# A change to a kernel

A Trainium2 kernel in raw Bass. Each change is traced through the code before it is run; then its result is given, and at the end why.

## The inputs

The reference program's inputs, by name, type and shape:

~~~text
x: float32 [3125, 128]
src: int32 [100000]
dst: int32 [100000]
edge_type_8: int32 [100000]
edge_weight1: float32 [100000, 1]
L0_gnn_W1l: float32 [128, 128]
L0_gnn_b1: float32 [128]
L0_gnn_W1r: float32 [128, 128]
L0_gnn_W2l: float32 [128, 128]
L0_gnn_b2: float32 [128]
L0_gnn_W2r: float32 [128, 128]
L1_gnn_q_w0: float32 [128, 128]
L1_gnn_q_b0: float32 [128]
L1_gnn_k_w0: float32 [128, 128]
L1_gnn_k_b0: float32 [128]
L1_gnn_v_w0: float32 [128, 128]
L1_gnn_v_b0: float32 [128]
L1_gnn_s_w0: float32 [128, 128]
L1_gnn_s_b0: float32 [128]
L1_gnn_q_w1: float32 [128, 128]
L1_gnn_q_b1: float32 [128]
L1_gnn_k_w1: float32 [128, 128]
L1_gnn_k_b1: float32 [128]
L1_gnn_v_w1: float32 [128, 128]
L1_gnn_v_b1: float32 [128]
L1_gnn_s_w1: float32 [128, 128]
L1_gnn_s_b1: float32 [128]
L2_gnn_Wq: float32 [128, 128]
L2_gnn_bq: float32 [128]
L2_gnn_Wk: float32 [128, 128]
L2_gnn_bk: float32 [128]
L2_gnn_Wv: float32 [128, 128]
L2_gnn_bv: float32 [128]
L2_gnn_Wo: float32 [128, 128]
L2_gnn_bo: float32 [128]
L2_gnn_edge_bias: float32 [8, 8]
L2_gnn_W1: float32 [128, 128]
L2_gnn_b1: float32 [128]
L2_gnn_W2: float32 [128, 128]
L2_gnn_b2: float32 [128]
L2_gnn_g1: float32 [128]
L2_gnn_be1: float32 [128]
L2_gnn_g2: float32 [128]
L2_gnn_be2: float32 [128]
L3_gnn_W1: float32 [128, 128]
L3_gnn_b1: float32 [128]
L3_gnn_W2: float32 [128, 128]
L3_gnn_b2: float32 [128]
~~~

## The kernel

This version passes the check below. Parts that the changes do not touch are left out, as marked.

~~~python
from contextlib import ExitStack
import concourse.bass as bass
from concourse import mybir
F32 = mybir.dt.float32
BF16 = mybir.dt.bfloat16
F8 = mybir.dt.float8e4
I32 = mybir.dt.int32
U8 = mybir.dt.uint8
ALU = mybir.AluOpType
ACT = mybir.ActivationFunctionType
AX = mybir.AxisListType
P = 128
N = 3125
E = 100000
D = 128
# ... lines 16 to 24 left out
GROUP = 14
GROUPS = 56
RING = 3
OUT = 2
# ... lines 29 to 91 left out
PASSES = len(KINDS)
# ... lines 93 to 104 left out
def in_stages(phase, after=0):
# ... lines 106 to 110 left out
def out_last(phase, after=0):
# ... lines 112 to 116 left out
def ordered(phase, order, after=0):
# ... lines 118 to 136 left out
def gnn_kernel(nc, A):
# ... lines 138 to 144 left out
    with ctx:
# ... lines 146 to 171 left out
        out_att = outs[:, :].rearrange("p (s j w) -> p s j w", s=OUT, j=GROUP)
        work = sb("work", [P, 8192])
# ... lines 174 to 213 left out
        before = sb("before", [P, 1], I32)
        small = sb("small", [P, 16])
        whole = sb("whole", [P, P])
        fenceT = sb("fenceT", [P, P])
        carT = sb("carT", [P, 3, P])
        carE = sb("carE", [P, 2, P])
        tails = sb("tails", [P, 3, D])
        contT = sb("contT", [P, P])
        contF = sb("contF", [P, P])
        head = sb("head", [P, AW])
        head_w = sb("head_w", [P, 3, HEADS])
        deg_sb = sb("deg_sb", [HI, LO])
        end_sb = sb("end_sb", [HI, LO])
        hist_tmp = sb("hist_tmp", [HI, LO])
        hist_pairs = sb("hist_pairs", [PAIR * HI, PAIR * LO])
        info = sb("info", [P, 5, NB])
        last_i = sb("last_i", [P, NB], I32)
        bn_st = sb("bn_st", [P, NB, 6])
        mean_var = sb("mean_var", [P, NB, 2])
        var = sb("var", [P, NB])
        root = sb("root", [P, NB])
        shift = var
        rinv = sb("rinv", [P, NB])
        rden = sb("rden", [P, NB, HEADS])
        UA = sb("UA", [P, 2, 2, HEADS, GROUP + 1])
        MLS = sb("MLS", [P, RING, 2, HEADS, GROUP + 1])
        MS, LS = MLS[:, :, 0, :, :], MLS[:, :, 1, :, :]
        fences = sb("fences", [P, 2, HEADS, GROUP + 1])
        DE = sb("DE", [P, 2, 2, HEADS, GROUP])
        LD = sb("LD", [P, 2, HEADS, GROUP + 1])
        last_rows = arena[0:NP, 0:NB * AW]
        kvq = arena[0:NP, NB * AW:NB * AW + QBUF * PER_BANK * 3 * D].rearrange(
            "p (s i f) -> p s i f", s=QBUF, f=3 * D)
        T1 = outs[:, 0:NB * D].rearrange("p (i f) -> p i f", f=D)
        aT = work[:, 0:NODES]
        T2 = work[:, NB * D:2 * NB * D].rearrange("p (i f) -> p i f", f=D)
        KN = KEEP[:, :].rearrange("p (i f) -> p i f", f=D)
        def node_rows(k):
            if KINDS[k] == SUM:
                return H
            w = AW if KINDS[k] == ATT else D
            return last_rows[:, 0:NB * w].rearrange("p (i f) -> p i f", f=w)
        dstf, bound, rank, column_no, later, equal = (work[:, i * STEPS:(i + 1) * STEPS] for i in range(6))
        rank_i = bound.bitcast(I32)
        column_no_i = later.bitcast(I32)
        part_less_i = rank[:, 0:P].bitcast(I32)
        below = arena[:, 0:SEVERAL * STEPS // 4].bitcast(U8).rearrange("p (a t) -> p a t", a=SEVERAL)
        other_i = arena[:, 7 * STEPS:8 * STEPS].bitcast(I32)
        other = arena[:, 8 * STEPS:9 * STEPS]
        edges_back = arena[:, 0:4 * STEPS].bitcast(I32).rearrange("p (t c) -> p t c", c=4)
        MORE_AT = NB * P + STEPS + GROUP * TYPES * (1 + HEADS)
        bias_flat = bias[:, :, :].rearrange("p t h -> p (t h)")
        brow = bias_flat[0:1, NB * P:NB * P + 17 * D].rearrange("p (i f) -> p i f", f=D)
        ROWS_AT = NB * P + 17 * D
        hot_hi = bias_flat[:, ROWS_AT:ROWS_AT + HEDGES * HI].bitcast(BF16).rearrange(
            "p (b j n e) -> p b j n e", b=2, j=HPAIRS, e=PAIR)
        LOW_AT = NB * P + STEPS
        brow_low = work[0:1, LOW_AT:LOW_AT + LINEAR * D].bitcast(BF16).rearrange("p (a i f) -> p a i f", a=2, f=D)
        brow_rest = work[0:1, LOW_AT + LINEAR * D:LOW_AT + 2 * LINEAR * D].rearrange("p (i f) -> p i f", f=D)
        GD, GS = GROUP * D, (GROUP + 1) * D
# ... lines 274 to 280 stand in the diff
        type_i = work[:, 6 * STEPS:7 * STEPS].bitcast(I32)
        hot_ty = work[:, NB * P + STEPS:NB * P + STEPS + GROUP * TYPES].rearrange("p (j k) -> p j k", k=TYPES)
        bias_k = work[:, NB * P + STEPS + GROUP * TYPES:MORE_AT].rearrange(
            "p (j h k) -> p j h k", k=TYPES, h=HEADS)
        REST_AT = 2 * NB * D + PER_BANK * D
        columns = work[:, LOW_AT + 17 * D + NB * P // 2:LOW_AT + 17 * D + NB * P // 2 + PICKED]
        columns_at = LOW_AT + 17 * D + NB * P // 2 + PICKED
        columns_turned = work[0:PICKED // 2, columns_at:columns_at + 2 * P].rearrange("p (a e) -> p a e", a=2)
        HOT = NB * P // 2
        hot_made = {(u, b): (bias_flat, work)[b][:, u * HOT:(u + 1) * HOT].bitcast(BF16).rearrange(
            "p (i e) -> p i e", e=P) for u in range(MAKE) for b in range(2)}
        hots_made = [flat[:, 0:MAKE * HOT].bitcast(BF16).rearrange("p (u i e) -> p u i e", u=MAKE, e=P)
                     for flat in (bias_flat, work)]
        source_rows = bias_flat[:, MAKE * HOT:MAKE * HOT + 2 * MAKE * P].rearrange("p (b u e) -> p b u e", b=2, u=MAKE)
        picked_rows = bias_flat[:, MAKE * HOT + 2 * MAKE * P:MAKE * HOT + 3 * MAKE * P].rearrange(
            "p (u e) -> p u e", u=MAKE)
        COUNT_AT = NB * SLOTS // 2
        count_sets = [arena[:, 0:COUNT_AT], arena[:, COUNT_AT:2 * COUNT_AT], outs[:, 0:COUNT_AT]]
        MASK_AT = FIRSTS * CELLS // 2
        masks = arena[0:FIRST_P, 0:MASK_AT].bitcast(BF16).rearrange("p (b c) -> p b c", b=FIRSTS)
        RAW_AT = MASK_AT + COPIES * SLICE
        raw = arena[:, MASK_AT:RAW_AT].bitcast(I32).rearrange("p (g e) -> p g e", e=SLICE)
        cell_no_i = arena[:, MASK_AT:MASK_AT + CELLS].bitcast(I32)
        lo_no_i = arena[:, RAW_AT:RAW_AT + P * RUN].bitcast(I32)
        crow = arena[:, RAW_AT:RAW_AT + 2 * 512].rearrange("p (b c) -> p b c", b=2)
        FLAT_AT = RAW_AT + 2 * 512
        flat_codes = arena[:, FLAT_AT:FLAT_AT + 2 * TURNED].bitcast(BF16).rearrange(
            "p (b a g e) -> p b a g e", b=2, a=2, e=SLICE)
        cell_no = outs[:, 0:CELLS]
        HOTS_AT = (P + KEYS) * BATCH // 2
        lo_hot = [outs[:, b * HOTS_AT:b * HOTS_AT + P * BATCH // 2].bitcast(BF16).rearrange(
            "p (h n c) -> p h n c", h=RUNS, c=RUN) for b in range(2)]
        key_hot = [outs[:, b * HOTS_AT + P * BATCH // 2:(b + 1) * HOTS_AT].bitcast(BF16).rearrange(
            "p (h n c) -> p h n c", h=RUNS, c=RUN) for b in range(2)]
        lo_no = outs[:, 2 * HOTS_AT:2 * HOTS_AT + P * RUN // 2].bitcast(BF16).rearrange("p (n c) -> p n c", c=RUN)
        TAB = COPIES * P // 2
        lo_tab = bias_flat[:, 0:TAB].bitcast(BF16)
        key_tab = bias_flat[:, TAB:2 * TAB].bitcast(BF16)
        key_no = bias_flat[:, 2 * TAB:2 * TAB + KEYS * RUN // 2].bitcast(BF16).rearrange("p (n c) -> p n c", c=RUN)
        SAME_AT = 7 * STEPS + 2 * BATCH
        code_i = work[:, SAME_AT:SAME_AT + STEPS].bitcast(I32)
        same = work[:, SAME_AT:SAME_AT + CELLS // 2].bitcast(BF16)
        REL_AT = SAME_AT + CELLS // 2 + 2 * BATCH
        key_no_i = work[:, REL_AT:REL_AT + KEYS * RUN].bitcast(I32)
        rel_i = work[:, REL_AT:REL_AT + TURNED].bitcast(I32).rearrange("p (g e) -> p g e", e=SLICE)
        lo_i = work[:, REL_AT + TURNED:REL_AT + 2 * TURNED].bitcast(I32).rearrange("p (g e) -> p g e", e=SLICE)
        running = [h_flat[:, b * SLOTS:(b + 1) * SLOTS].rearrange("p (r c) -> p r c", r=WIN) for b in range(2)]
        SROWS_AT = 2 * SLOTS
        slot_rows = [h_flat[0:CHALF, SROWS_AT + b * 2 * WIN * D:SROWS_AT + (b + 1) * 2 * WIN * D] for b in range(2)]
        HLO_AT = SROWS_AT + 4 * WIN * D
        hot_lo = h_flat[:, HLO_AT:HLO_AT + HEDGES * LO].bitcast(BF16).rearrange(
            "p (b j n e) -> p b j n e", b=2, j=HPAIRS, e=PAIR)
        ua_flat = UA[:, :, :, :, :].rearrange("p b a h t -> p (b a h t)")
        cell_slice = ua_flat[:, 0:COPIES].bitcast(I32)
        cell_window = ua_flat[:, 32:32 + COPIES]
        cell_after = ua_flat[:, 64:64 + COPIES]
        cell_after_i = ua_flat[:, 96:96 + COPIES].bitcast(I32)
        firsts_i = ua_flat[0:FIRST_P, 128:128 + FIRSTS].bitcast(I32)
# ... lines 339 to 351 left out
        def by_edge(a):
            return a.rearrange("p (f t) -> p t f", t=GROUP + 1)[:, 1:GROUP + 1, :]
        def column(a, t):
            return a.rearrange("p (f t) -> p f t", t=GROUP + 1)[:, :, t]
        banks_ps = ctx.enter_context(nc.psum_tensor("banks_ps", [P, 4 * 512], F32))
        bank = [banks_ps[:, b * 512:(b + 1) * 512] for b in range(4)]
# ... lines 358 to 362 left out
        msg = banks_ps[:, 0:GS]
        prod = pair_ps[:, 0:GD].rearrange("p (j f) -> p j f", j=GROUP)
        next_q = pair_ps[:, GD:GS]
# ... lines 366 to 371 left out
        LA = banks_ps[:, GS:GS + HEADS * (GROUP + 1)].rearrange("p (h t) -> p h t", h=HEADS)
# ... lines 373 to 404 left out
        s_on = sem("carried_on")
# ... lines 406 to 408 left out
        s_att = sem("att_steps")
        s_weigh = sem("weights_exped")
        s_rows = sem("att_rows_laid")
# ... lines 412 to 502 left out
        rows_base = {k: per_att(k, lambda j: 2) + scanned(k, -1) + k - 2 for k in range(PASSES)}
# ... lines 504 to 544 left out
        def slot_out(k, g):
            return out_att[:, g % OUT, :, :] if KINDS[k] == ATT else out_plain
        block = ctx.enter_context(nc.Block())
        @block.vector
        def _(v):
            done = [0]
            def step(ins, mark=None):
                done[0] += 1
                ins.then_inc(s_vec, 1)
                v.wait_ge(s_vec, done[0])
                if mark:
                    MARK[mark] = done[0]
# ... lines 557 to 583 left out
            def mapped(name, src, dst, b, row, more, mark=None):
                for i in range(*BLOCKS[b]):
                    ins = v.scalar_tensor_tensor(src[0:NP, i, :], src[0:NP, i, :], mean_var[0:NP, i, 0:1],
# ... lines 587 to 589 left out
                for i in range(*BLOCKS[b]):
                    ins = v.scalar_tensor_tensor(dst[0:NP, i, :], src[0:NP, i, :], rinv[0:NP, i:i + 1], more(i),
# ... lines 592 to 696 left out
            step(v.tensor_copy(tails[:, 1, :], small[:, 1:2].to_broadcast([P, P])))
            step(v.tensor_copy(tails[:, 0, :], small[:, 3:4].to_broadcast([P, P])), "whole")
# ... lines 699 to 717 left out
            ahead = work[:, 5 * STEPS:6 * STEPS].rearrange("p (g j) -> p g j", j=SPAN)
# ... lines 719 to 748 left out
            def cell_hots(n):
# ... lines 750 to 754 left out
                for hot, tab, no, width in ((lo_hot, lo_tab, lo_no, P), (key_hot, key_tab, key_no, KEYS)):
                    wide = [P, RUNS, width, RUN]
                    ins = v.tensor_tensor(hot[n % 2], tab[:, mine].rearrange("p (h c) -> p h c", c=RUN).unsqueeze(2)
# ... lines 758 to 822 left out
            def plain_group(k, g):
                v.wait_ge(s_spread, scanned(k, g))
                v.tensor_tensor_scan(sums_plain, decay_plain, msg, 0.0, ALU.add, ALU.max).then_inc(s_agg, 1)
# ... lines 826 to 832 left out
            def one_hots(k, g):
                v.wait_ge(s_tile, made_group(k, g) + 1)
                for u in made(k):
                    for piece in range(PIECES):
                        t0, t1 = piece * PIECE, (piece + 1) * PIECE
                        ins = v.tensor_tensor(hot_made[u, g % 2][:, t0:t1, :],
# ... lines 839 to 841 left out
            def take_block_apart(k, b):
# ... lines 843 to 850 left out
                rest = work[:, REST_AT:REST_AT + (b1 - b0) * D].rearrange("p (i f) -> p i f", f=D)
# ... lines 852 to 878 left out
                                    typef[:, first:first + GROUP].unsqueeze(2).to_broadcast([P, GROUP, TYPES]),
                                    iota_ps[:, 0:TYPES].unsqueeze(1).to_broadcast([P, GROUP, TYPES]),
                                    ALU.is_equal).then_inc(s_bias, 1)
                elif part == 1:
                    v.tensor_tensor(bias_k,
                                    hot_ty.unsqueeze(2).to_broadcast([P, GROUP, HEADS, TYPES]),
                                    ebias_ps.unsqueeze(1).to_broadcast([P, GROUP, HEADS, TYPES]),
                                    ALU.mult).then_inc(s_bias, 1)
                else:
                    v.tensor_reduce(bias[:, first:first + GROUP, :], bias_k, AX.X, ALU.add).then_inc(s_bias, 1)
            def part_a(k, g):
                s, b, first = g % RING, g % 2, g * GROUP
                n = 0
                def chain(ins):
                    nonlocal n
                    n += 1
                    ins.then_inc(s_att, 1)
                    v.wait_ge(s_att, after_a(k, g, n))
                wide = [P, GROUP, D]
                v.wait_ge(s_laid, g + (att_number(k) * GROUPS + 1))
                chain(v.copy_predicated(prod, late[:, first:first + GROUP].unsqueeze(2).to_broadcast(wide),
                                        next_q.unsqueeze(1).to_broadcast(wide)))
                if g + 1 < GROUPS:
                    move_on(k, g + 1)
                else:
                    part_b(k, g - 1)
                v.wait_ge(s_land[s], landed(k, g))
                chain(v.tensor_tensor(prod, prod, ring[:, s, :, 0:D], ALU.mult))
                scores = UA[:, b, 1, :, 1:GROUP + 1].rearrange("p h j -> p j h")
                chain(v.tensor_reduce(scores, prod.rearrange("p j (h c) -> p j h c", c=CH), AX.X, ALU.add))
                if k == 4:
                    chain(v.tensor_tensor(scores, scores, bias[:, first:first + GROUP, :], ALU.add))
                chain(v.tensor_tensor_scan(flat(MS[:, s, :, :]), flat(fences[:, b, :, :]), flat(UA[:, b, 1, :, :]), 0.0,
                                           ALU.add, ALU.max))
                chain(v.tensor_tensor(UA[:, b, 0, :, 1:GROUP + 1], MS[:, s, :, 0:GROUP],
                                      fences[:, b, :, 1:GROUP + 1], ALU.add))
                chain(v.tensor_tensor(DE[:, b, :, :, :], UA[:, b, :, :, 1:GROUP + 1],
                                      MS[:, s, :, 1:GROUP + 1].unsqueeze(1).to_broadcast([P, 2, HEADS, GROUP]),
                                      ALU.subtract))
                assert n == A_STEPS[k]
            def move_on(k, g):
                if g % SHARE == 0:
                    return
                rows3, left, n = window[:, g // SHARE % 2, :, :], QROWS - g % SHARE, window_moved(k, g)
                if n > 1:
                    v.wait_ge(s_moved, n - 1)
                v.copy_predicated(rows3[:, 0:left, :], next_on[:, g:g + 1].unsqueeze(2).to_broadcast([P, left, D]),
                                  rows3[:, 1:1 + left, :]).then_inc(s_moved, 1)
            def flat(a):
                return a.rearrange("p h t -> p (h t)")
            def part_b(k, g):
                s, b = g % RING, g % 2
                n = 0
                def chain(ins):
                    nonlocal n
                    n += 1
                    ins.then_inc(s_att, 1)
                    v.wait_ge(s_att, after_b(k, g, n))
                v.wait_ge(s_weigh, g * 3 + (weigh_base[k] + 3))
                v.wait_ge(s_on, g + (att_number(k) * GROUPS + 1))
                chain(v.tensor_tensor_scan(flat(LS[:, s, :, :]), flat(LD[:, b, :, :]), flat(LA), 0.0,
                                           ALU.mult, ALU.add))
# ... lines 941 to 951 stand in the diff
                turned = cin_ps[:, 0:3 * P].rearrange("p (a q) -> p a q", a=3)
                if KINDS[k] == MAX:
                    step(v.tensor_tensor_scan(carT[:, 0, :], fenceT[:, :], turned[:, 0, :], NEG, ALU.add, ALU.max))
                else:
                    m = carT[:, 1, :]
                    step(v.tensor_tensor_scan(m, fenceT[:, :], turned[:, 1, :], 0.0, ALU.add, ALU.max))
                    step(v.tensor_copy(carE[:, 0, 0:1], fenceT[:, 0:1]))
                    step(v.tensor_tensor(carE[:, 0, 1:P], m[:, 0:P - 1], fenceT[:, 1:P], ALU.add))
                    step(v.tensor_tensor(carE[:, 0, :], carE[:, 0, :], m, ALU.subtract))
                    step(v.tensor_tensor(carE[:, 1, :], turned[:, 1, :], m, ALU.subtract), f"carry_in{k}")
                    v.wait_ge(s_cexp, att_number(k) + 1)
                    for i in (0, 2):
                        step(v.tensor_tensor(carT[:, i, :], turned[:, i, :], carE[:, 1, :], ALU.mult))
                        step(v.tensor_tensor_scan(carT[:, i, :], carE[:, 0, :], carT[:, i, :], 0.0,
                                                  ALU.mult, ALU.add))
                for i in (0, 1, 2) if KINDS[k] == ATT else (0,):
                    by_max = KINDS[k] == MAX or i == 1
                    step(v.memset(tails[:, i, 0:1], NEG if by_max else 0.0))
                    step(v.tensor_tensor(tails[:, i, 1:P], carT[:, i, 0:P - 1], (contF if by_max else contT)[:, 1:P],
                                         ALU.add if by_max else ALU.mult), f"carry{k}")
            def join_heads(k):
                v.wait_ge(s_cout, k - 1)
                if KINDS[k] != ATT:
                    v.wait_ge(s_head, 16 * (k - 1))
                    step(v.tensor_tensor(head[:, 0:D], head[:, 0:D], cout_ps[:, 0:D], ALU.max), f"head{k}")
                    return
                before_o, before_m, before_l = (cout_ps[:, i * P:(i + 1) * P].rearrange("p (h c) -> p h c", c=CH)
                                                for i in range(3))
                mx, dn = head[:, D:D + HEADS], head[:, D + HEADS:AW]
                wide = [P, HEADS, CH]
                step(v.tensor_copy(head_w[:, 2, :], before_m[:, :, 0]))
                v.wait_ge(s_head, 16 * (k - 1))
                step(v.tensor_tensor(head_w[:, 0, :], mx, head_w[:, 2, :], ALU.max))
                step(v.tensor_tensor(head_w[:, 1, :], mx, head_w[:, 0, :], ALU.subtract))
                step(v.tensor_tensor(head_w[:, 2, :], head_w[:, 2, :], head_w[:, 0, :], ALU.subtract), f"head_in{k}")
                v.wait_ge(s_hexp, att_number(k) + 1)
                old, new = head_w[:, 2, :], head_w[:, 1, :]
                vals = head[:, 0:D].rearrange("p (h c) -> p h c", c=CH)
                more = tails[:, 0, :].rearrange("p (h c) -> p h c", c=CH)
                step(v.tensor_tensor(vals, vals, new.unsqueeze(2).to_broadcast(wide), ALU.mult))
                step(v.tensor_tensor(more, before_o, old.unsqueeze(2).to_broadcast(wide), ALU.mult))
                step(v.tensor_tensor(vals, vals, more, ALU.add))
                step(v.tensor_tensor(dn, dn, new, ALU.mult))
                step(v.tensor_tensor(old, old, before_l[:, :, 0], ALU.mult))
                step(v.tensor_tensor(dn, dn, old, ALU.add))
                step(v.tensor_copy(mx, head_w[:, 0, :]), f"head{k}")
            def finish_setup():
                v.wait_ge(s_far, 1)
                step(v.tensor_scalar(slow_i[:, :], flag_ps[:, 300:301], 0.0, None, ALU.is_gt))
                step(v.tensor_scalar(small[:, 6:7], flag_ps[:, 300:301], 0.0, None, ALU.is_equal))
                step(v.tensor_scalar(late[:, :], work[:, 5 * STEPS:6 * STEPS], 0.0, small[:, 6:7], ALU.is_gt, ALU.mult),
                     "windows")
                step(v.tensor_copy(typef, type_i[:, :]))
                v.wait_ge(s_flagT, 1)
                step(v.tensor_copy(whole[:, :], flag_ps[:, 0:P]))
                step(v.tensor_copy(contT[:, :], flag_ps[:, P:2 * P]))
                step(v.tensor_scalar(contF[:, :], contT[:, :], -1.0, -NEG, ALU.add, ALU.mult))
                step(v.tensor_scalar(fenceT[:, :], whole[:, :], -1.0, -NEG, ALU.add, ALU.mult))
                step(v.memset(LD[:, :, :, :], 0.0))
                step(v.memset(ones_bf[:, :], 1.0))
            def prepare_weights():
                v.wait_ge(s_weights, 16 * N_WEIGHTS)
                step(v.tensor_copy(ebias_ps, ebias[:, :, :].rearrange("p k h -> p h k")))
                for name in ("L1_gnn_q_w0", "L1_gnn_q_w1", "L2_gnn_Wq"):
                    step(v.tensor_scalar(W[:, wi[name], :], W[:, wi[name], :], SCALE, None, ALU.mult))
                for name in ("L1_gnn_q_b0", "L1_gnn_q_b1", "L2_gnn_bq"):
                    step(v.tensor_scalar(brow[:, bi[name], :], brow[:, bi[name], :], SCALE, None, ALU.mult))
                parts = brow3[0:1, :, :], brow_low[:, 0, :, :], brow_low[:, 1, :, :]
                rest = brow[:, 0:LINEAR, :]
                for i, part in enumerate(parts):
                    step(v.tensor_copy(part, rest), "biases")
                    if i < 2:
                        step(v.tensor_tensor(brow_rest, rest, part, ALU.subtract))
                        rest = brow_rest
            def run_pass(k):
                if KINDS[k] != ATT:
                    begin_hots(k)
                    for g in range(GROUPS):
                        plain_group(k, g)
                    v.wait_ge(s_agg, scanned(k, GROUPS - 1))
                else:
                    part_a(k, 0)
                    for g in range(GROUPS):
                        if g + 1 < GROUPS:
# ... lines 1036 to 1043 stand in the diff
                             f"tails{k}")
            def fence_flags():
                step(v.tensor_scalar(flags[:, :, :], flags[:, :, :], -1.0, -NEG, ALU.add, ALU.mult), "fences")
            def degrees():
                v.wait_ge(s_hist, HGROUPS + 2)
                step(v.tensor_copy(hist_pairs[:, :], hist_ps[0:PAIR * HI, 0:PAIR * LO]), "pairs")
                step(v.memset(MLS[:, :, :, :, :], 0.0))
                v.wait_ge(s_hist, HGROUPS + 3)
                step(v.tensor_copy(deg_sb[:, :], hist_ps[0:HI, 256:256 + LO]))
                step(v.memset(hist_tmp[:, :], 1.0))
                step(v.tensor_tensor_scan(end_sb[:, :], hist_tmp[:, :], deg_sb[:, :], 0.0, ALU.mult, ALU.add),
                     "row_totals")
                v.wait_ge(s_off, 1)
                step(v.tensor_copy(small[0:HI, 4:5], flag_ps[0:HI, 256:257]))
                step(v.tensor_scalar(end_sb[:, :], end_sb[:, :], small[0:HI, 4:5], None, ALU.add), "info")
            deg, end, has, per_degree, tmp_n = (info[0:NP, i, :] for i in range(5))
            def node_tables():
                v.wait_ge(s_infold, 32)
                step(v.tensor_scalar(end, end, -1.0, 0.0, ALU.add, ALU.max))
                step(v.tensor_copy(last_i[0:NP, :], end))
                step(v.tensor_single_scalar(sum_i, last_i[:, :], SLICE.bit_length() - 1, ALU.arith_shift_right))
                step(v.tensor_copy(node_cell, sum_i))
                step(v.tensor_single_scalar(sum_i, node_no_i, WIN.bit_length() - 1, ALU.arith_shift_right))
                step(v.tensor_copy(node_part, sum_i))
                step(v.tensor_tensor(node_cell, node_cell, node_part, ALU.add))
                step(v.tensor_scalar(node_cell, node_cell, float(CELLS - 1), None, ALU.min))
                step(v.tensor_scalar(node_part, node_cell, 0.5 - CHALF / 2, 1.0 / CHALF, ALU.add, ALU.mult))
                step(v.tensor_scalar(node_part, node_part, ROUND, -ROUND, ALU.add, ALU.add))
                step(v.tensor_copy(node_part_i, node_part))
                step(v.tensor_single_scalar(node_part_i, node_part_i, 1, ALU.bitwise_and))
                step(v.tensor_copy(node_half, node_part_i))
                step(v.tensor_single_scalar(node_part_i, node_no_i, WIN - 1, ALU.bitwise_and))
                step(v.tensor_scalar(node_cell, node_cell, float(2 * WIN), None, ALU.mult))
                step(v.scalar_tensor_tensor(node_cell, node_part, -float(CBLOCK), node_cell, ALU.mult, ALU.add))
                step(v.scalar_tensor_tensor(node_cell, node_half, 1.0 - CBLOCK, node_cell, ALU.mult, ALU.add))
                step(v.tensor_copy(node_half, node_part_i))
                step(v.scalar_tensor_tensor(sum_i, node_half, 2.0, node_cell, ALU.mult, ALU.add), "last")
                step(v.tensor_scalar(has, deg, 1.0, None, ALU.min))
                step(v.tensor_scalar(tmp_n, deg, 1.0, None, ALU.max))
                step(v.reciprocal(tmp_n, tmp_n))
                step(v.tensor_tensor(per_degree, tmp_n, has, ALU.mult))
            def joined(k, b, name):
                v.wait_ge(s_node[b], node_count(k, b))
                rows3 = tiles(node_rows(k), b)
                if KINDS[k] == SUM:
                    step(v.tensor_tensor(rows3, rows3, spread(per_degree, b), ALU.mult))
                    v.wait_ge(s_act, job_end(f"xw{k}", b))
                    step(v.tensor_tensor(rows3, rows3, tiles(KN, b), ALU.add), f"{name}_{b}")
                else:
                    step(v.tensor_tensor(rows3, rows3, spread(has, b), ALU.mult))
                    step(v.tensor_tensor(rows3, rows3, tiles(H, b), ALU.add), f"{name}_{b}")
            def attended(k, b, mark=None):
                b0, b1 = BLOCKS[b]
                v.wait_ge(s_node[b], node_count(k, b))
                rows3 = tiles(node_rows(k), b)
                r3 = rden[0:NP, b0:b1, :]
                dens = rows3[:, :, D + HEADS:AW]
                if k == 4:
                    step(v.tensor_scalar(dens, dens, 1e-16, None, ALU.add))
                step(v.reciprocal(r3, dens))
                step(v.tensor_tensor(r3, r3, spread(has, b, HEADS), ALU.mult))
                vals = rows3[:, :, 0:D].rearrange("p i (h c) -> p i h c", c=CH)
                step(v.tensor_tensor(vals, vals, r3.unsqueeze(3).to_broadcast([NP, b1 - b0, HEADS, CH]), ALU.mult),
                     mark)
            def projected(k, name, b, n_w):
                b0, b1 = BLOCKS[b]
                used = kvq_count(k, b) - 16 * kvq_stores(b)
                if b == 0:
                    v.wait_ge(s_brow, 16 * (att_number(k) + 1))
                if used:
                    v.wait_ge(s_kvq[b % QBUF], used)
                for i in range(b0, b1):
                    j = JOB[name, b][0] + i - b0
                    ps = bank[j % 4][0:NP, :]
                    v.wait_ge(s_pe, j + 1)
                    if n_w == 4:
                        v.tensor_tensor(KN[0:NP, i, :], ps[:, 3 * D:4 * D], bias_row[0:NP, 3 * D:4 * D], ALU.add)
                    v.tensor_tensor(kvq[:, b % QBUF, i - b0, :], ps[:, 0:3 * D], bias_row[0:NP, 0:3 * D],
                                    ALU.add).then_inc(s_evict, 1)
                v.wait_ge(s_evict, job_end(name, b))
# ... lines 1124 to 1130 stand in the diff
                v.wait_ge(s_pe, j + 1)
                ps = bank[j % 4][0:NP, 0:(b1 - b0) * D].rearrange("p (i f) -> p i f", f=D)
                v.tensor_tensor(tiles(dst, b), ps, tiles(residual, b), ALU.add).then_inc(s_evict, 1)
                v.wait_ge(s_evict, TAKEN[j])
            def plus(dst, a, b, mark=None):
                step(v.tensor_tensor(dst, dst, a, ALU.add), mark)
            v.wait_ge(s_cells, 1)
            cells_pass()
            for stage, b in ordered("sage1", (0, 1)):
                if stage == 0:
                    joined(0, b, "lin0")
                else:
                    take_block_apart(1, b)
            v.wait_ge(s_brows, 16)
            counts_pass()
            fence_flags()
            for stage, b in ordered("sage2", (3, 2, 1, 0, 4)):
                if stage == 0:
                    joined(1, b, "lin1")
                elif stage == 1:
                    v.wait_ge(s_relu, NBLK + b + 1)
                    plus(tiles(XR, b), tiles(H, b), b)
                    moments("in2", XR, b)
                elif stage == 2:
                    inverse_root("in2", b, True)
                elif stage == 4:
                    projected(2, "qkvs2", b, 4)
                    if b == NBLK - 1:
                        clear_carries(2, "qkvs2")
            run_pass(2)
            carry_scan(2)
            join_heads(2)
            for stage, b in out_last("conv1"):
                if stage == 0:
                    attended(2, b)
                    plus(tiles(node_rows(2), b)[:, :, 0:D], tiles(KN, b), b, f"in3_{b}")
                elif stage == 1:
                    projected(3, "qkvs3", b, 4)
                    if b == NBLK - 1:
                        clear_carries(3, "qkvs3")
            run_pass(3)
            carry_scan(3)
            join_heads(3)
            for stage, b in out_last("conv2"):
                if stage == 3:
                    projected(4, "qkv4", b, 3)
                    if b == NBLK - 1:
                        clear_carries(4, "qkv4")
                elif stage == 0:
                    attended(3, b)
                    plus(tiles(XR, b), tiles(KN, b), b)
                    plus(tiles(XR, b), tiles(node_rows(3), b)[:, :, 0:D], b)
                    moments("in4", XR, b)
                elif stage == 1:
                    inverse_root("in4", b, True)
            v.wait_ge(s_norm, 3 * NBLK)
            xr3 = XR[0:NP, :, :]
# ... lines 1188 to 1225 left out
        def _(act):
# ... lines 1227 to 1244 left out
            def lay_counts(n):
# ... lines 1246 to 1251 left out
                for i in range(2):
                    first = WIN * (n % PER_CBLOCK * BATCH + i * each)
                    ins = act.copy(count_set(0, b)[:, :, first:first + WIN * each].rearrange(
                                       "p t (c r) -> p c t r", r=WIN),
                                   bank[n % 2 * 2 + i][:, 0:each * KEYS].rearrange("p (c t r) -> p c t r", c=each, r=WIN))
                ins.then_inc(s_counts, 1)
            def lay_tables(j):
                g0, g1 = j * TURN, min((j + 1) * TURN, COPIES)
                act.wait_ge(s_turn, j + 1)
                act.copy(lo_tab[:, g0 * P:g1 * P], cin_ps[:, 0:(g1 - g0) * P])
                act.copy(key_tab[:, g0 * P:g1 * P], cout_ps[:, 0:(g1 - g0) * P]).then_inc(s_tabs, 1)
            def lay_slots(k, b):
                act.wait_ge(s_lin, at(k, b) + 1)
                if at(k, b) >= 2:
                    act.wait_ge(s_slots[b % 2], slots_stored(k, b) - 16)
                act.copy(slot_rows[b % 2], cout_ps[0:CHALF, 0:2 * WIN * D]).then_inc(s_slot, 1)
            def cells_pass():
                act.wait_ge(s_turned, 1)
                act.copy(columns_turned, cin_ps[0:PICKED // 2, 0:2 * P].rearrange("p (a e) -> p a e", a=2))\
                    .then_inc(s_turned_sb, 1)
                for j in range(CROW_PIECES):
                    n = min(PIECE_CELLS + 1, CELLS - j * PIECE_CELLS)
                    act.wait_ge(s_crow, j + 1)
                    if j >= 2:
                        act.wait_ge(s_vec, MARK[f"same{j - 2}"])
                    act.copy(crow[:, j % 2, 0:n], crow_ps[j][:, 0:n]).then_inc(s_crow_sb, 1)
                for b in range(2):
                    lay_tables(b)
                    for n in batches(b):
                        lay_counts(n)
                for j in range(2, TURNS):
                    lay_tables(j)
                for b in range(2, NCB):
                    for n in batches(b):
                        lay_counts(n)
                    lay_slots(0, b - 2)
                lay_slots(0, NCB - 2)
                lay_slots(0, NCB - 1)
            def take_root(name, b):
                b0, b1 = BLOCKS[b]
                act.wait_ge(s_vec, MARK[f"var_{name}_{b}"])
                act.activation(root[0:NP, b0:b1], var[0:NP, b0:b1], ACT.Sqrt).then_inc(s_root, 1)
            def scale_rows(name, b):
                act.wait_ge(s_vec, MARK[f"rinv_{name}_{b}"])
                for i in range(*BLOCKS[b]):
                    ins = act.activation(H[0:NP, i, :], XR[0:NP, i, :], ACT.Relu, bias=shift[0:NP, i:i + 1],
                                         scale=rinv[0:NP, i:i + 1])
                ins.then_inc(s_norm, 1)
                scaled[0] += 1
                NORM[name, b] = scaled[0]
            def stage_far(k, s, first):
                act.copy(near_idx[:, s, 0, :], src_i[:, bass.ds(first, GROUP)]).then_inc(s_idx, 1)
                act.activation(near_idx[:, s, 1, :], dst_i[:, bass.ds(first, GROUP)], ACT.Copy)\
                    .then_inc(s_idx, 1)
            def weigh(k, b, g):
                act.wait_ge(s_att, after_a(k, g, A_STEPS[k]))
                act.activation(LD[:, b, :, 1:GROUP + 1], DE[:, b, 0, :, :], ACT.Exp).then_inc(s_weigh, 1)
                act.activation(dB[b].rearrange("p (h c t) -> p h c t", h=HEADS, c=CH)[:, :, :, 1:GROUP + 1],
                               DE[:, b, 0, :, :].unsqueeze(2).to_broadcast([P, HEADS, CH, GROUP]), ACT.Exp)\
                    .then_inc(s_weigh, 1)
# ... lines 1312 to 1318 stand in the diff
                    carry_on(s, 1 - b)
                act.wait_ge(s_store[b], store_done)
# ... lines 1321 to 1327 stand in the diff
            def last_max(s, b):
                act.copy(UA[:, b, 1, :, 0], MS[:, (s - 1) % RING, :, GROUP])
            def lay_queries(k, s, b, g):
                first_of = g // SHARE + 1 if g else 0
                if g == 0 or g % SHARE == SHARE - 1 and g + 1 < GROUPS:
                    act.wait_ge(s_window[first_of % 2], window_landed(k, first_of))
                last_max(s, b)
                lay_fences(b, g)
                rows3 = window[:, g // SHARE % 2, :, :]
                if g % SHARE:
                    act.wait_ge(s_moved, window_moved(k, g))
                act.copy(next_q, rows3[:, 1, :])
                act.copy(prod, rows3[:, 0, :].unsqueeze(1).to_broadcast([P, GROUP, D])).then_inc(s_laid, 1)
            def lay_far(k, s, b, g):
                last_max(s, b)
                lay_fences(b, g)
                act.wait_ge(s_query, (g + (att_number(k) * GROUPS + 1)) * (16 * GROUP))
                act.copy(prod, far_q[k]).then_inc(s_laid, 1)
            def begin_carry(k):
                weigh(k, 0, 0)
                act.wait_ge(s_vec, MARK[f"cleared{k}"])
                carry_on(RING - 1, 0)
            def weigh_last(k):
                weigh(k, (GROUPS - 1) % 2, GROUPS - 1)
                carry_on((GROUPS - 2) % RING, (GROUPS - 1) % 2)
            def near_pass(k):
                lay_queries(k, 0, 0, 0)
                begin_carry(k)
                lay_queries(k, 1, 1, 1)
                for g in range(GROUPS):
                    if g + 2 < GROUPS:
                        weigh(k, (g + 1) % 2, g + 1)
                        lay_queries(k, (g + 2) % RING, g % 2, g + 2)
                    if g + 1 == GROUPS:
                        weigh_last(k)
                    lay_rows(k, g % RING, g % 2, g, stored(k, g))
            def far_pass(k):
                for s in range(RING):
                    stage_far(k, s, s * GROUP)
                lay_far(k, 0, 0, 0)
                begin_carry(k)
                lay_far(k, 1, 1, 1)
                def far_group(s, b, g, store_done):
                    weigh(k, 1 - b, g + 1)
                    lay_far(k, (s + 2) % RING, b, g + 2)
                    lay_rows(k, s, b, g, store_done)
                    stage_far(k, s, (g + RING) * GROUP)
                SIX = RING * OUT
                whole_sixes = (GROUPS - RING) // SIX
                with act.Fori(0, whole_sixes) as it:
                    for i in range(SIX):
                        far_group(i % RING, i % OUT, it * SIX + i, it * (16 * SIX // OUT) + stored(k, i))
                for g in range(whole_sixes * SIX, GROUPS):
                    if g + 1 == GROUPS:
                        weigh_last(k)
                    if g + 2 < GROUPS:
                        weigh(k, (g + 1) % 2, g + 1)
# ... lines 1385 to 1388 left out
            def run_pass(k):
# ... lines 1390 to 1400 left out
                for g in range(GROUPS + 1):
                    if g:
                        lay_sums(k, g - 1)
                    if g < GROUPS:
                        act.copy(decay_plain.rearrange("p (f t) -> p f t", t=GROUP + 1),
# ... lines 1406 to 1408 left out
                        act.copy(by_edge(msg)[:, 0:landed_to, :], ring_plain[:, g % RING, 0:landed_to, :])
                        if picks(k, g):
                            act.wait_ge(s_upright, made_group(k, g) + 1)
                            act.copy(by_edge(msg)[:, landed_to:GROUP, :], upright_ps[g % 2])
                        act.copy(column(msg, 0), column(sums_plain, GROUP) if g else zero_bf[:, 0:D])\
# ... lines 1414 to 1416 left out
            def lay_sums(k, g):
# ... lines 1418 to 1423 left out
                for j0, j1 in HALVES if g == GROUPS - 1 else [(0, GROUP)]:
                    act.copy(out_plain[:, j0:j1, :], by_edge(sums_plain)[:, j0:j1, :]).then_inc(s_rows, 1)
# ... lines 1426 to 1511 left out
        def _(pe):
# ... lines 1513 to 1540 left out
            def carry_turns(k):
                n = 3 if KINDS[k] == ATT else 1
                if KINDS[k] == ATT:
                    pe.wait_ge(s_vec, MARK[f"tails{k}"])
                else:
                    pe.wait_ge(s_rows, rows_base[k] + GROUPS + 1)
                for i in range(n):
                    src = tails[:, i, :] if KINDS[k] == ATT else out_plain[:, GROUP - 1, :]
# ... lines 1549 to 1551 left out
                for i in range(n):
                    ins = pe.transpose(cout_ps[:, i * P:(i + 1) * P], tails[:, i, :], ident[:, :])
# ... lines 1554 to 1658 left out
            def slot_linear(k, b):
# ... lines 1660 to 1664 left out
                for r in range(WIN):
                    for h in range(2):
                        c0, c1 = h * CHALF, min((h + 1) * CHALF, n)
                        column = (2 * r + h) * D
                        ins = pe.matmul(cout_ps[0:c1 - c0, column:column + D], running[b % 2][:, r, c0:c1],
# ... lines 1670 to 1723 left out
            pe.matmul(flag_ps[:, P:2 * P], tails[:, 1, :], ident[:, :], start=True, stop=True)
            pe.matmul(flag_ps[:, 0:P], tails[:, 0, :], ident[:, :], start=True, stop=True).then_inc(s_flagT, 1)
# ... lines 1726 to 1801 left out
        def _(sp):
# ... lines 1803 to 1838 left out
            def store_rows(k):
# ... lines 1840 to 1845 left out
                for g in range(GROUPS):
                    for half, (j0, j1) in enumerate(HALVES if g == GROUPS - 1 else [(0, GROUP)]):
                        if KINDS[k] == ATT:
                            sp.wait_ge(s_rows, rows_base[k] + 2 * (g + 1) + half)
                        else:
                            sp.wait_ge(s_rows, rows_base[k] + g + 1 + half)
                        sp.dma_start(dst[:, (g * GROUP + j0) * w:(g * GROUP + j1) * w],
                                     slot_out(k, g)[:, j0:j1, :].rearrange("p j f -> p (j f)"))\
# ... lines 1854 to 1946 left out
        def _(pool):
# ... lines 1948 to 2013 left out
            def take_block_apart(b):
# ... lines 2015 to 2017 left out
                rest = work[:, REST_AT:REST_AT + (b1 - b0) * D].rearrange("p (i f) -> p i f", f=D)
# ... lines 2019 to 2109 left out
~~~

## The check

Each version is built for the chip and then run in the instruction-level simulator with its race detector on. The run must end, and the outputs must be finite and agree with the reference within bounds. A version can fail by a data race, a semaphore race, a deadlock, NaN or inf, wrong values, a read of memory that it has not written, or a refusal by the build. The simulator fills memory that was never written with NaN and refuses most reads of bytes that still belong to an earlier tile. The race detector takes semaphore waits and drains, with what follows from them, as order. Queue order serves between TensorE's matmuls and transposes, except in the row-tile case below; on another engine it does not order a compute instruction's write after an earlier compute instruction's read, whatever the distance. It also counts as data races, when nothing orders them, two engines on one PSUM bank and 32-partition quadrant, reads included; two matmuls from different row tiles of one tiling mode into one bank and quadrant; and two Pool instructions in which different Q7 cores both read or both write the same 16 partitions, the cores being counted from each operand's start partition. A wait on an engine's compute instruction covers its earlier compute instructions. Most reads of SBUF or PSUM bytes last written under another tensor's name are refused, padding included.

## Change 1, to the kernel above

~~~diff
--- before.py
+++ after.py
@@ -274,7 +274,6 @@
         far_q = {k: (KEEP[:, 0:GD] if k == 4 else H[:, 0:GROUP, :].rearrange("p j f -> p (j f)"))
                  .rearrange("p (j f) -> p j f", j=GROUP) for k in range(PASSES) if KINDS[k] == ATT}
         dB = [work[:, b * GS:(b + 1) * GS] for b in range(2)]
-        OS = [work[:, (2 + b) * GS:(3 + b) * GS] for b in range(2)]
         lohi = work[:, 0:STEPS].bitcast(BF16).rearrange("p (a t) -> p a t", a=2)
         lohi_i = work[:, 2 * STEPS:4 * STEPS].bitcast(I32).rearrange("p (a t) -> p a t", a=2)
         typef = work[:, NB * P:NB * P + STEPS]
@@ -941,11 +940,11 @@
                 vals = ring[:, s, :, D:2 * D].rearrange("p j (h c) -> p j h c", c=CH)
                 wts = LA[:, :, 1:GROUP + 1].rearrange("p h j -> p j h").unsqueeze(3).to_broadcast(
                     [P, GROUP, HEADS, CH])
+                if g:
+                    v.wait_ge(s_rows, rows_base[k] + 2 * g)
                 chain(v.tensor_tensor(by_edge(msg).rearrange("p j (h c) -> p j h c", c=CH), vals, wts,
                                       ALU.mult))
-                if g >= 2:
-                    v.wait_ge(s_rows, rows_base[k] + 2 * (g - 1))
-                chain(v.tensor_tensor_scan(OS[b], dB[b], msg, 0.0, ALU.mult, ALU.add))
+                chain(v.tensor_tensor_scan(msg, dB[b], msg, 0.0, ALU.mult, ALU.add))
                 assert n == B_STEPS
             def carry_scan(k):
                 v.wait_ge(s_cin, cin_count(k))
@@ -1036,8 +1035,7 @@
                             part_a(k, g + 1)
                         if g + 2 != GROUPS:
                             part_b(k, g)
-                    b = (GROUPS - 1) % 2
-                    step(v.tensor_copy(tails[:, 0, :], column(OS[b], GROUP)))
+                    step(v.tensor_copy(tails[:, 0, :], column(msg, GROUP)))
                     for i, a in ((1, MS), (2, LS)):
                         step(v.tensor_copy(tails[:, i, :].rearrange("p (h c) -> p h c", c=CH),
                                            a[:, (GROUPS - 1) % RING, :, GROUP].unsqueeze(2).to_broadcast([P, HEADS, CH])),
@@ -1124,7 +1122,7 @@
             def clear_carries(k, name):
                 v.wait_ge(s_evict, job_end(name, NBLK - 1))
                 step(v.memset(banks_ps[:, :], 0.0))
-                step(v.memset(work[:, 0:4 * GS], 0.0), f"cleared{k}")
+                step(v.memset(work[:, 0:2 * GS], 0.0), f"cleared{k}")
             def with_residual(name, dst, residual, b):
                 b0, b1 = BLOCKS[b]
                 j = JOB[name, b][0]
@@ -1312,7 +1310,7 @@
             def carry_on(s, to):
                 act.activation(LA[:, :, 1:GROUP + 1], DE[:, to, 1, :, :], ACT.Exp).then_inc(s_weigh, 1)
                 act.copy(LA[:, :, 0], LS[:, s, :, GROUP])
-                act.copy(column(msg, 0), column(OS[1 - to], GROUP)).then_inc(s_on, 1)
+                act.copy(column(msg, 0), column(msg, GROUP)).then_inc(s_on, 1)
             def lay_rows(k, s, b, g, store_done):
                 act.wait_ge(s_att, after_b(k, g, B_STEPS))
                 if not (isinstance(g, int) and g >= GROUPS - 2):
@@ -1321,7 +1319,7 @@
                 act.copy(out_att[:, b, :, D:AW].rearrange("p j (a h) -> p j a h", a=2),
                          MLS[:, s, :, :, 1:GROUP + 1].rearrange("p a h j -> p j a h")).then_inc(s_rows, 1)
                 for j0, j1 in HALVES if isinstance(g, int) and g == GROUPS - 1 else [(0, GROUP)]:
-                    act.copy(out_att[:, b, j0:j1, 0:D], by_edge(OS[b])[:, j0:j1, :]).then_inc(s_rows, 1)
+                    act.copy(out_att[:, b, j0:j1, 0:D], by_edge(msg)[:, j0:j1, :]).then_inc(s_rows, 1)
             def lay_fences(b, g):
                 act.copy(fences[:, b, :, :],
                          flags[:, bass.ds(g, 1), :].to_broadcast([P, HEADS, GROUP + 1]))
~~~

### Trace

1. Hunks in order.
 - Setup: `OS`, two SBUF buffers at `work[:, 2*GS:4*GS]`, is removed.
 - `part_b`: a wait `if g: v.wait_ge(s_rows, rows_base[k] + 2 * g)` is placed before the multiply into `msg`. The old wait for `g >= 2` before the last scan goes. That scan now writes `msg` in place of `OS[b]`.
 - `run_pass` (Vector): `tails[:, 0, :]` is copied from `column(msg, GROUP)`.
 - `clear_carries`: the memset covers `work[:, 0:2*GS]` rather than `4*GS`.
 - `carry_on` (Scalar): `column(msg, 0)` is taken from `column(msg, GROUP)`.
 - `lay_rows` (Scalar): the value rows are copied from `by_edge(msg)`.

2. Geometry. `GS = 15 * 128 = 1920` and `msg = banks_ps[:, 0:1920]`. A bank is 512 fp32 columns, so `msg` fills banks 0 to 2 and columns 1536..1919 of bank 3. `LA` begins at column 1920, which is also bank 3. `OS` lived in SBUF, so accesses that were SBUF reads are now PSUM reads on all four banks.

3. Operand legality. `v.tensor_tensor_scan(msg, dB[b], msg, ...)` has one SBUF input and one PSUM input, with an fp32 PSUM output. The Trainium skill (PSUM) allows VectorE at most one tensor input from PSUM and 4-byte writes; both hold. The multiply keeps `vals` in SBUF and `wts` in PSUM. Scalar reads PSUM legally. The scan reads element i and writes element i at the same address, so aliasing is exact and ascending. Nothing here refuses the build.

4. Does the in-place carry have the right values? After `part_b(g)`, position t=14 of each feature holds its running sum. `carry_on` for g+1 copies t=14 into t=0, and `lay_rows` reads t=1..14 only, so column 0 may be overwritten first. For g=0, `begin_carry` copies from `msg` column 14. `clear_carries` has set it to 0.0 through `v.memset(banks_ps[:, :], 0.0)`, with the wait `s_vec >= MARK["cleared{k}"]`. The carry is 0 as before, and no byte is unwritten.

5. Does the smaller memset leave a reader? The names that read `work[:, 2*GS:4*GS]` as `OS` are gone from the printed lines, while `dB` stays within `0:2*GS`. Column 0 of each `dB` feature is still cleared.

6. Can the new wait block for ever? For g=1 it asks `rows_base + 2`, which is met by the two increments of `lay_rows(0)`. Scalar reaches `lay_rows(0)` after `weigh(1)` and `lay_queries(2)`. It needs `after_b(0)`, which part_b(0) gives without a rows wait. `weigh(1)` needs part_a(1), which Vector does before part_b(0). At g=54, called inside part_a(55), it asks `+108`, from `lay_rows(53)`; Scalar does that before `weigh_last`. At g=55 it asks `+110`, from `lay_rows(54)`. That follows `weigh_last`, whose `weigh(55)` needs part_a(55), which ends without needing `lay_rows(54)`. `s_store` waits only on earlier stores. The counts close with no cycle.

7. Does the new wait protect the overwrite of `msg`? The multiply of group g comes after both row copies of group g-1, so `lay_rows(g-1)` reads of `msg` precede it. This closes the write-after-read on the bytes.

8. Bank 3, by contrast, has an earlier Vector access in `part_b`. The order there is `v.wait_ge(s_weigh, g*3 + (weigh_base[k]+3))`, `v.wait_ge(s_on, ...)`, then `tensor_tensor_scan(flat(LS...), ..., flat(LA), ...)`, and only afterwards the `s_rows` wait. Is the read of `LA` ordered against Scalar's copy out of `msg`? Scalar in `lay_rows(0)` waits for `after_b(0)`, then calls `carry_on(s, 1 - b)`, then waits on `s_store`, copies `MLS`, then copies `by_edge(msg)`. Taking the pass's own counts: `begin_carry` gives `s_weigh` 3 and `s_on` 1; `weigh(1)` brings 5; the `carry_on` in `lay_rows(0)` brings `s_weigh` 6 and `s_on` 2.

9. Vector at part_b(1) asks for `s_weigh >= 1*3+3 = 6` and `s_on >= 2`. Both are met by `carry_on`, before Scalar copies `msg`. So the `LS` scan of group 1 may read bank 3 (`LA`) while the copy of group 0 reads bank 3 (`msg` columns 1536..1919), on the same partitions.

10. Might another wait order them? Between part_b(0) and part_b(1) Vector runs part_a(2). Its `s_laid` wait asks for 3, met by `lay_queries(2)`, which Scalar issues before `lay_rows(0)`. `s_land` concerns the ring loads, and `s_moved` and `s_att` in these parts are Vector's own steps. The copy itself waits for `after_b(0)` and `s_store`, neither of which needs part_b(1). No order exists in either direction. The check covers a wait's earlier instructions, not later ones. The far pass has the same sequence: `weigh`, `lay_far`, `lay_rows`.

11. Are two reads a fault? The Trainium skill (PSUM) says two engines on one bank and quadrant collide, reads against reads included, at disjoint columns too. The check names the same. In the earlier version the copy read `OS` in `work`, so this overlap did not exist. A middle trip such as g=20 is identical: `s_on` for group 20 comes from `lay_rows(19)` before its row copy.

12. The end of the pass: after part_b(55), Vector issues `step(v.tensor_copy(tails[:, 0, :], column(msg, GROUP)))` with no printed wait on `s_rows`. Scalar's `lay_rows(55)` copies `msg` after `after_b(55)`. Both read the same banks unordered, a second instance of the same kind.

13. Ranking: values, counts, operand rules and initialisation hold. The first fault met is the unordered pair on bank 3 at group 1 of the first attention pass; it follows from the semaphore order whatever the timing. The forecast is a data race reported as a PSUM bank conflict between Vector's `LA` scan and Scalar's row copy.

Verdict before the run: it fails with a data race (chance of passing: 4 in 100).

### Result

The version failed with a data race.

~~~text
PsumBankConflict: PSUM bank conflict (core 0): DVE READ(banks_ps) and the earlier Activation READ(banks_ps) both use PSUM bank 3, partitions 0-31, and nothing orders them: the earlier instruction is Activation instruction #477 and engine DVE is only synchronized with Activation instructions through #475.
Prior Instruction I-11393 : ACT TensorCopy out=[dt.float32@outs_set:[[4032, 128], [144, 14], [1, 128]]] in=[dt.float32@banks_ps_set+1:[[2048, 128], [1, 14], [15, 128]]]  update:S[att_rows_laid]++1
Current Instruction I-2424 : DVE TensorScalarPtr wait:S[carried_on]>=2 out=[dt.float32@MLS_set+360:[[720, 128], [1, 120]]] in=[dt.float32@LD_set+120:[[240, 128], [1, 120]], 0, dt.float32@banks_ps_set+1920:[[2048, 128], [1, 120]]] op0=AluOpType.mult reverse0=False op1=AluOpType.add reverse1=False apply_transpose=False is_tensor_scalar_addr=False is_scalar_tensor_tensor=True is_tensor_tensor_scan=True negate_second_output=False  update:S[att_steps]++1
~~~

## Trying a fix

Steps 8 and 9 found it. Activation #477 is the value copy in `lay_rows(0)`; #475 is the `carried_on` copy that satisfies the scan's `S[carried_on]>=2`. Hence `LA` at column 1920 meets `msg` in bank 3. Step 12's `tails` copy needs the same cure.

~~~diff
--- before.py
+++ after.py
@@ -936,4 +936,6 @@
                 v.wait_ge(s_weigh, g * 3 + (weigh_base[k] + 3))
                 v.wait_ge(s_on, g + (att_number(k) * GROUPS + 1))
+                if g:
+                    v.wait_ge(s_rows, rows_base[k] + 2 * g)
                 chain(v.tensor_tensor_scan(flat(LS[:, s, :, :]), flat(LD[:, b, :, :]), flat(LA), 0.0,
                                            ALU.mult, ALU.add))
@@ -941,6 +943,4 @@
                 wts = LA[:, :, 1:GROUP + 1].rearrange("p h j -> p j h").unsqueeze(3).to_broadcast(
                     [P, GROUP, HEADS, CH])
-                if g:
-                    v.wait_ge(s_rows, rows_base[k] + 2 * g)
                 chain(v.tensor_tensor(by_edge(msg).rearrange("p j (h c) -> p j h c", c=CH), vals, wts,
                                       ALU.mult))
@@ -1036,4 +1036,5 @@
                         if g + 2 != GROUPS:
                             part_b(k, g)
+                    v.wait_ge(s_rows, rows_base[k] + 2 * GROUPS + 1)
                     step(v.tensor_copy(tails[:, 0, :], column(msg, GROUP)))
                     for i, a in ((1, MS), (2, LS)):
~~~

The `s_rows` wait now precedes the `LA` scan, so both row copies of the previous group are complete. The final wait counts 2 * 55 + 3 = 113 increments, because the last group stores two halves. Neither wait closes a cycle: `lay_rows` needs only the finished `part_b` of its group and earlier stores. The remaining risk is a left-out user of banks 0 to 3, or of the no longer cleared part of `work`. Chance of passing: 87 in 100.

The patched version passed the check.

The pass confirms the two waits together; the hunk before the `tails` copy was not tested alone, and the patched version was not run on a chip. The patch cures the fault and keeps the in-place scan; it gives up the overlap of the `LS` scan with the previous row copies. "`lay_rows` needs only the finished `part_b`" leaves out Scalar's queue: up to g=53, `weigh(g+1)` stands before `lay_rows(g)` and needs `part_a(g+1)`, which Vector issues before `part_b(g+1)`. The risk from left-out users was a guess.

## Why change 1 failed

The rule is in the check and on the Trainium skill's PSUM page: two engines may not use one bank and 32-partition quadrant unordered, reads included. Before the change the row copy read `OS` in `work`, which is SBUF, so no wait was needed between it and the `LA` scan.

A chip would be harmed if the two overlap in time (not run): the PSUM page reports error 1004 and wrong data for ScalarE and VectorE reads in one bank and quadrant.

The trace in hindsight. Steps 8 to 11 decided it.

Step 6 is false at "That follows `weigh_last`": in `near_pass`, `lay_rows(54)` is issued in trip 54 and `weigh_last` only in trip 55. It still closes, since `lay_rows(54)` needs `part_b(54)`, which runs inside `part_a(55)`.

The other counts recompute: `s_weigh` 3, 5, 6; waits +2, +108, +110.

Step 10 leaned on unprinted `s_land` loads; the message settles that nothing orders this pair. Step 12's second fault, on the `tails` copy, was not reached by the failing run; the patched version waits for `rows_base[k]` + 113 there and passed.

To carry over. When a buffer moves from SBUF into a PSUM bank that another tensor shares, check every access of another engine to that bank in the same 32-partition quadrants, neighbouring columns and reads included. Where nothing orders such an access yet, the wait must come before the first of them; a wait before the first write to the moved bytes may be too late.
